# A change to a kernel

A Trainium2 kernel in Tile. Each change is traced through the code before it is run; then its result is given, and at the end why.

## The inputs

From the reference program:

~~~python
kernel_name = 'mk_gnn_preln_d1_gnn_r8_e49cb8'
_drawn_inputs = setup_inputs
def setup_inputs(seed: int=0):
    np.random.seed(seed)
    _w = jnp.asarray
    def _rec_inputs():
        import jax
        import jax.numpy as jnp
        _gk = jax.random.key(seed)
        x = -0.0003713 + 1 * jax.random.normal(jax.random.fold_in(_gk, 1), (6250, 256), jnp.float32)
        src = jax.random.randint(jax.random.fold_in(_gk, 2), (100000,), 0, 6250, jnp.int32)
        dst = jax.random.randint(jax.random.fold_in(_gk, 3), (100000,), 0, 6250, jnp.int32)
        _o = jnp.argsort(dst, stable=True)
        src = src[_o]
        dst = dst[_o]
        return (x, src, dst)
    x, src, dst = _rec_inputs()
    def _L0_gnn_setup():
        import jax, jax.numpy as jnp
        import numpy as np
        N = 6250
        E = 100000
        C = 256
        NOUT = 64
        NL = 4
        def _glorot(key, shape):
            fan_in, fan_out = (shape[-2], shape[-1])
            lim = np.sqrt(6.0 / (fan_in + fan_out)).astype(np.float32)
            return jax.random.uniform(key, shape, jnp.float32, -lim, lim)
        key = jax.random.key(seed)
        ks = jax.random.split(key, 16)
        inp = {'x': jax.random.normal(ks[0], (N, C), jnp.float32), 'src': jax.random.randint(ks[1], (E,), 0, N, jnp.int32), 'dst': jax.random.randint(ks[2], (E,), 0, N, jnp.int32), 'W1s': _glorot(ks[3], (NL - 1, C, C)), 'b1s': jax.random.normal(ks[4], (NL - 1, C), jnp.float32) * 0.01, 'W2s': _glorot(ks[5], (NL - 1, C, C)), 'b2s': jax.random.normal(ks[6], (NL - 1, C), jnp.float32) * 0.01, 'W3s': _glorot(ks[7], (NL - 1, C, C)), 'b3s': jax.random.normal(ks[8], (NL - 1, C), jnp.float32) * 0.01, 'cW1': _glorot(ks[9], (C, C)), 'cb1': jax.random.normal(ks[10], (C,), jnp.float32) * 0.01, 'cW2': _glorot(ks[11], (C, NOUT)), 'cb2': jax.random.normal(ks[12], (NOUT,), jnp.float32) * 0.01, 'cW3': _glorot(ks[13], (NOUT, C)), 'cb3': jax.random.normal(ks[14], (C,), jnp.float32) * 0.01}
        return inp
    _L0_gnn_all = _L0_gnn_setup()
    _L0_gnn_in = {k: v for k, v in _L0_gnn_all.items() if k in ('W1s', 'b1s', 'W2s', 'b2s', 'W3s', 'b3s', 'cW1', 'cb1', 'cW2', 'cb2', 'cW3', 'cb3')}
    del _L0_gnn_all
    return {'x': x, 'src': src, 'dst': dst, 'L0_gnn_W1s': _L0_gnn_in['W1s'], 'L0_gnn_b1s': _L0_gnn_in['b1s'], 'L0_gnn_W2s': _L0_gnn_in['W2s'], 'L0_gnn_b2s': _L0_gnn_in['b2s'], 'L0_gnn_W3s': _L0_gnn_in['W3s'], 'L0_gnn_b3s': _L0_gnn_in['b3s'], 'L0_gnn_cW1': _L0_gnn_in['cW1'], 'L0_gnn_cb1': _L0_gnn_in['cb1'], 'L0_gnn_cW2': _L0_gnn_in['cW2'], 'L0_gnn_cb2': _L0_gnn_in['cb2'], 'L0_gnn_cW3': _L0_gnn_in['cW3'], 'L0_gnn_cb3': _L0_gnn_in['cb3']}
def setup_inputs(seed=0):
    import zlib
    import numpy as np
    out = dict(_drawn_inputs(seed))
    spreads = {}
    factors = {'x': 36.531,
     'L0_gnn_b1s': 64.0,
     'L0_gnn_b2s': 39.015,
     'L0_gnn_b3s': 29.823,
     'L0_gnn_cb1': 200.0,
     'L0_gnn_cb2': 200.0,
     'L0_gnn_cb3': 200.0}
    for name, (base, spread) in spreads.items():
        noise = np.random.default_rng([zlib.crc32(name.encode()), seed]).standard_normal(out[name].shape)
        drawn = base * np.exp(spread * noise) if base else spread * noise
        out[name] = jnp.asarray(drawn.astype(out[name].dtype))
    for name, factor in factors.items():
        out[name] = (out[name] * factor).astype(out[name].dtype)
    return out
~~~

## The kernel

This version passes the check below. Parts that the changes do not touch are left out, as marked.

~~~python
from contextlib import ExitStack
import concourse.bass as bass
import concourse.tile as tile
from concourse import mybir
from concourse.masks import make_identity
from concourse._compat import with_exitstack
F32 = mybir.dt.float32
I32 = mybir.dt.int32
U8 = mybir.dt.uint8
F32R = mybir.dt.float32r
BF16 = mybir.dt.bfloat16
AF = mybir.ActivationFunctionType
OP = mybir.AluOpType
PSUM = bass.MemoryType.PSUM
DRAM = bass.MemoryType.DRAM
P = 128
# ... lines 17 to 36 left out
):
    nc = tc.nc
    N, C = x.shape
    (E,) = src.shape
    NLAYER = W1s.shape[0]
    NOUT = cW2.shape[1]
    EPS = 1e-5
    KC = C // P
    NT = -(-N // P)
    LAST = N - (NT - 1) * P
    EC = -(-E // P)
    NB = NT + 1
# ... lines 49 to 52 left out
    GN = 4
    groups = [(t, min(GN, NT - t)) for t in range(0, NT, GN)]
    const = ctx.enter_context(tc.tile_pool(name="const", bufs=1))
    dram = ctx.enter_context(tc.tile_pool(name="dram", bufs=1, space=DRAM))
    ident = const.tile([P, P], F32, name="ident")
    make_identity(nc, ident)
    iota_lo = const.tile([P, P], F32, name="iota_lo")
    nc.gpsimd.iota(iota_lo, pattern=[[1, P]], base=0, channel_multiplier=0,
                   allow_small_or_imprecise_dtypes=True)
# ... lines 62 to 69 left out
    slots = dram.tile([P * NSLOT, 1], I32, name="slots")
# ... lines 71 to 107 left out
    with tc.tile_pool(name="prep", bufs=1) as prep, tc.tile_pool(
        name="norm", bufs=2
    ) as norm, tc.tile_pool(
        name="prep_ps", bufs=2, space=PSUM
    ) as pps, tc.tile_pool(name="prep_ps1", bufs=1, space=PSUM) as pps1:
# ... lines 113 to 133 left out
        hi = prep.tile([P, EC], F32, name="hi")
# ... lines 135 to 145 left out
        nc.gpsimd.iota(before_i, pattern=[[1, P]], base=0, channel_multiplier=-1)
        before = prep.tile([P, P], F32, name="before")
        nc.vector.tensor_scalar(before, before_i, 0.0, None, op0=OP.is_gt)
        iota_t = prep.tile([P, NSLOT], F32, name="iota_t")
        nc.gpsimd.iota(iota_t, pattern=[[1, NSLOT]], base=0, channel_multiplier=0,
                       allow_small_or_imprecise_dtypes=True)
# ... lines 152 to 161 left out
        tiles = prep.tile([P, NB], F32, name="tiles")
# ... lines 163 to 165 left out
        base = prep.tile([P, NB], F32, name="base")
# ... lines 167 to 169 left out
        nc.tensor.matmul(prior, before, cnt, start=True, stop=True)
# ... lines 171 to 180 left out
        first = prep.tile([P, 1], F32, name="first")
# ... lines 182 to 192 left out
        for b in range(NB):
            run = pps.tile([P, EC], F32, name="run")
# ... lines 195 to 197 left out
        slot = prep.tile([P, EC], I32, name="slot")
        nc.vector.tensor_copy(slot, rank)
        lane = prep.tile([P, EC], I32, name="lane")
        nc.vector.tensor_scalar(lane, slot, P - 1, None, op0=OP.bitwise_and)
        nc.vector.tensor_scalar(slot, slot, 7, None, op0=OP.arith_shift_right)
        addr = prep.tile([P, EC], I32, name="addr")
        nc.vector.scalar_tensor_tensor(addr, lane, float(NSLOT), slot, op0=OP.mult, op1=OP.add)
        scatters = []
        for c in range(EC):
            st = nc.gpsimd.indirect_dma_start(
                out=slots[:, :],
                out_offset=bass.IndirectOffsetOnAxis(ap=addr[:, c:c + 1], axis=0),
                in_=packed[:, c:c + 1],
                in_offset=None,
            )
            tc.declare_no_dep(st.ins, group="scatter", reason="each edge has a slot of its own")
# ... lines 214 to 216 left out
        held = prep.tile([P, NSLOT], I32, name="held")
# ... lines 218 to 224 left out
        nc.vector.tensor_scalar(idx, held, 7, None, op0=OP.arith_shift_right)
        held_lo = prep.tile([P, NSLOT], I32, name="held_lo")
        nc.vector.tensor_scalar(held_lo, held, P - 1, None, op0=OP.bitwise_and)
# ... lines 228 to 234 left out
    def load_b(name, ap):
# ... lines 236 to 238 left out
        with nc.allow_non_contiguous_dma(reason="a bias, by partition"):
            nc.scalar.dma_start(out=t, in_=ap.rearrange("(k p) -> p k", p=p))
        return t
    def load_bcast(name, ap):
        t = wpool.tile([P, C], F32, name=name)
        nc.scalar.dma_start(out=t, in_=bass.AP(tensor=ap.tensor, offset=ap.offset,
# ... lines 245 to 247 left out
    for l in range(NLAYER):
# ... lines 249 to 259 left out
    hots = ctx.enter_context(tc.tile_pool(name="hots", bufs=AHEAD + 4))
    ps_e = ctx.enter_context(tc.tile_pool(name="ps_e", bufs=3, space=PSUM))
    ps_m = ctx.enter_context(tc.tile_pool(name="ps_m", bufs=5, space=PSUM))
    def aggregate(table):
        rows, hot, at = {}, {}, {}
        def ready(j):
            rows[j] = gath.tile([P, C], F32, name="rows")
            nc.gpsimd.indirect_dma_start(
                out=rows[j], out_offset=None, in_=table[:, :],
                in_offset=bass.IndirectOffsetOnAxis(ap=idx[:, j:j + 1], axis=0),
# ... lines 270 to 272 left out
        with tc.manual_schedule(engines={mybir.EngineType.DVE}):
            for j in range(AHEAD):
                ready(j)
            for j in range(NTILE):
                if j % GR == 0:
                    _, at = nc.values_load_multi_w_load_instructions(
# ... lines 279 to 285 left out
                dest = acc[:, bass.ds(at[j % GR], C)]
                nc.vector.tensor_tensor(dest, dest, sums, OP.add)
    def dense(hin, k, w, b, m, width, name):
# ... lines 289 to 291 left out
        for i in range(mc):
            ps = ps_m.tile([P, GN * P], F32, name="ps")
            for c in range(k):
                nc.tensor.matmul(ps[:mp, :width], w[:, c, i * P:i * P + mp], hin[:, c, :width],
                                 start=(c == 0), stop=(c == k - 1))
            nc.scalar.activation(ht[:mp, i, :width], ps[:mp, :width], AF.Relu, bias=b[:mp, i:i + 1])
        return ht
    def mlp(weights, mid, table):
        w1, b1, w2, b2, w3, b3 = weights
        for t0, n in groups:
            width = n * P
            ht = work.tile([P, KC, GN * P], F32, name="ht")
            for c in range(KC):
                ps = ps_m.tile([P, GN * P], F32, name="ps")
                for i in range(n):
                    nc.tensor.transpose(ps[:, i * P:(i + 1) * P],
                                        acc3[:, t0 + i, c * P:(c + 1) * P], ident)
                nc.vector.tensor_copy(ht[:, c, :width], ps[:, :width])
            h1 = dense(ht, KC, w1, b1, C, width, "h1")
            h2 = dense(h1, KC, w2, b2, mid, width, "h2")
            if table is None:
                xt = load_x(work, t0, n)
                nc.gpsimd.tensor_tensor(xt[:, :n, :], xt[:, :n, :],
                                        b3[:, None, :].to_broadcast([P, n, C]), OP.add)
                o = work.tile([P, GN, C], F32, name="o")
            for i in range(0, n, 2):
                m = min(2, n - i)
                ps = ps_m.tile([P, 2, C], F32, name="ps")
                for q in range(m):
                    cols = slice((i + q) * P, (i + q + 1) * P)
                    if table is None:
                        nc.tensor.matmul(ps[:, q, :], h2[:mid, 0, cols], w3, start=True, stop=True)
                    else:
                        for c in range(KC):
                            nc.tensor.matmul(ps[:, q, :], h2[:, c, cols], w3[:, c, :],
                                             start=(c == 0), stop=(c == KC - 1))
                if table is None:
                    nc.vector.tensor_tensor(o[:, i:i + m, :], ps[:, :m, :], xt[:, i:i + m, :], OP.add)
                else:
                    nc.vector.tensor_tensor(acc3[:, t0 + i:t0 + i + m, :], ps[:, :m, :],
                                            b3[:, None, :].to_broadcast([P, m, C]), OP.add)
# ... lines 333 to 336 left out
    for l in range(NLAYER):
        aggregate(tables[l])
        mlp(layers[l], C, tables[l + 1])
    aggregate(tables[NLAYER])
    mlp(head, NOUT, None)
@with_exitstack
def sorted_edges(
# ... lines 344 to 347 left out
    src: bass.AP,
    dst: bass.AP,
# ... lines 350 to 362 left out
):
    nc = tc.nc
    N, C = x.shape
    (E,) = src.shape
    NLAYER = W1s.shape[0]
    NOUT = cW2.shape[1]
    EPS = 1e-5
    KC = C // P
    NT = -(-N // P)
    LAST = N - (NT - 1) * P
    GD = 4
    NSUB = 2 * NT
    GSUB = 64 // GD
    HW = NT * GD
    W = 512
    AHEAD = 3
    BATCH = 4
    Q = P // 4
    TS = 9
    T = 2 * TS
    CUT = (3, 5)
    ROUNDS = [(3, 3), (4, 4), (0, 5), (1, 6), (2, 7), (None, 8)]
    EB = -(-E // P)
    NEAR = 11 * P
    EC = 892
    FULL = 112
    assert NSUB < P and FULL * EC < E <= FULL * EC + EC + 1
    gone = [(0, 4), (4, 4), (8, 4), (12, 4), (16, 3), (44, 4), (48, 1)]
    panels = [(19, 3), (22, 4), (26, 4), (30, 4), (34, 3), (37, 3), (40, 4), (44, 4)]
    S0 = 2 * panels[0][0]
    assert gone[-2] == panels[-1] and sorted(
        b + i for b, n in gone[:-2] + gone[-1:] + panels for i in range(n)) == list(range(NT))
    NQ = len(gone)
    PW = 4 * T
    left = [T * sum(n for _, n in gone[:q]) for q in range(NQ + 1)]
    const = ctx.enter_context(tc.tile_pool(name="const", bufs=1))
    dram = ctx.enter_context(tc.tile_pool(name="dram", bufs=1, space=DRAM))
    ps_g = ctx.enter_context(tc.tile_pool(name="ps_g", bufs=1, space=PSUM))
    ps_m = ctx.enter_context(tc.tile_pool(name="ps_m", bufs=2, space=PSUM))
    XY = const.tile([P, NT, 2 * C], F32R, name="XY")
    ident = const.tile([P, P], F32, name="ident")
    ident_r = const.tile([P, P], F32R, name="ident_r")
    clT = const.tile([P, 2, GSUB, NSUB - S0], BF16, name="clT")
    cT, loT = clT[:, 0], clT[:, 1]
    idx = const.tile([P, left[NQ]], I32, name="idx")
    rel = const.tile([P, left[NQ]], F32, name="rel")
    colf = const.tile([P, P], F32, name="colf")
# ... lines 410 to 412 left out
    tables = [dram.tile([N, C], F32, name=f"table{l}") for l in range(NLAYER + 1)]
    w31d = [dram.tile([P, (KC + 1) * C], F32, name=f"w31_{l}") for l in range(NLAYER)]
    mats = [dram.tile([P, n, NT * P], U8, name=f"mat{p}") for p, (_, n) in enumerate(panels)]
    def rows_io(ap, t0, n, sb, load):
        whole = n if t0 + n < NT or LAST == P else n - 1
        if whole:
            d = ap[t0 * P:(t0 + whole) * P, :].rearrange("(t p) c -> p t c", p=P)
            s = sb[:, :whole, :]
            nc.sync.dma_start(out=s if load else d, in_=d if load else s)
        if whole < n:
            for r0, r1 in ((0, LAST // 16 * 16), (LAST // 16 * 16, LAST)):
                d = ap[(t0 + whole) * P + r0:(t0 + whole) * P + r1, :]
                s = sb[r0:r1, whole, :]
                nc.sync.dma_start(out=s if load else d, in_=d if load else s)
# ... lines 427 to 431 left out
    def load_biases(pool):
        R = 3 * NLAYER + 2
# ... lines 434 to 441 left out
        bias = const.tile([P, KC, R], F32, name="bias")
        def turn():
            ps = ps_m.tile([P, W], F32, name="ps")
            for k in range(KC):
                nc.tensor.transpose(ps[:, k * R:(k + 1) * R], rows[:, k * P:(k + 1) * P],
                                    ident[:R, :R])
            nc.scalar.copy(bias, ps[:, :KC * R].rearrange("p (k r) -> p k r", k=KC))
        n = NLAYER + 1
        return turn, ([bias[:, :, l] for l in range(n)],
                      [bias[:, :, n + l] for l in range(NLAYER)] + [bias[:, :, R - 1]],
                      [bias[:, :, n + NLAYER + l] for l in range(NLAYER)])
    def fused(pool, w3_aps, w1_aps):
        loaded = []
        def load(l):
            if l < NLAYER:
                loaded.append((load_w("w3", w3_aps[l], pool, nc.scalar, bufs=2),
                               load_w("w1n", w1_aps[l], pool, nc.scalar, bufs=2)))
        load(0)
        load(1)
        yield
        for l in range(NLAYER):
            w3, w1 = loaded[l]
            w3t = pool.tile([P, KC, C], F32, name="w3t", bufs=1)
            for k in range(KC):
                ps = ps_m.tile([P, W], F32, name="ps")
                for i in range(KC):
                    nc.tensor.transpose(ps[:, i * P:(i + 1) * P], w3[:, i, k * P:(k + 1) * P],
                                        ident)
                nc.scalar.copy(w3t[:, k, :], ps[:, :C])
            b3b = pool.tile([P, KC, P], F32, name="b3b", bufs=1)
            nc.gpsimd.tensor_copy(b3b, b3[l][:, :, None].to_broadcast([P, KC, P]))
            yield
            w = pool.tile([P, KC + 1, C], F32, name="w31", bufs=1)
            for i in range(KC + 1):
                ps = ps_m.tile([P, W], F32, name="ps")
                for k in range(KC):
                    left = w3t[:, k, i * P:(i + 1) * P] if i < KC else b3b[:, k, :]
                    nc.tensor.matmul(ps[:, :C], left, w1[:, k, :], start=(k == 0),
                                     stop=(k == KC - 1))
                nc.scalar.copy(w[:, i, :], ps[:, :C])
# ... lines 482 to 500 stand in the diff
        ones = pool.tile([P, P], F32, name="ones", bufs=1)
        nc.vector.memset(ones, 1.0)
        edge = pool.tile([P, GSUB + 1], F32, name="edge", bufs=1)
        nc.gpsimd.iota(edge, pattern=[[-GD, GSUB + 1]], base=0, channel_multiplier=0,
                       allow_small_or_imprecise_dtypes=True)
        nc.gpsimd.tensor_scalar(edge, edge, 0.5, None, op0=OP.add)
        firsts = pool.tile([1, EB], F32, name="near", bufs=1)
        nc.vector.tensor_copy(firsts, firsts_i)
        half = pool.tile([P, 2], F32, name="half", bufs=1)
        junk = pool.tile([P, NEAR], BF16, name="junk", bufs=1)
        for h in range(2):
            e0, e1 = h * (EB // 2), EB // 2 if h == 0 else EB
            ps = ps_m.tile([P, W], F32, name="ps")
            nc.tensor.matmul(ps[:NSUB, :e1 - e0], ones[0:1, :NSUB], firsts[:, e0:e1],
                             start=True, stop=True)
            nc.vector.tensor_scalar(junk[:NSUB, e0:e1], ps[:NSUB, :e1 - e0], low[:NSUB, 0:1], None,
                                    op0=OP.is_lt, op1=OP.add, accum_out=half[:NSUB, h:h + 1])
        at = pool.tile([P, 1], F32, name="at_f", bufs=1)
        nc.vector.tensor_tensor(at[:NSUB], half[:NSUB, 0:1], half[:NSUB, 1:2], OP.add)
        nc.vector.tensor_scalar(at[:NSUB], at[:NSUB], -1.0, float(P), op0=OP.add, op1=OP.mult)
# ... lines 521 to 531 stand in the diff
            nc.gpsimd.iota(place_i[:, q, :], pattern=[[1, PW]], base=T * b, channel_multiplier=-TS)
# ... lines 533 to 569 stand in the diff
        nc.vector.tensor_copy(both[:NSUB, 0:1], first[:NSUB, 0:1])
        nc.vector.tensor_copy(both[:NSUB, 1:2], low[:NSUB])
        nc.vector.tensor_scalar(some[:NSUB], place_i[:NSUB], float(TS - 1), None, op0=OP.is_le)
        nc.vector.scalar_tensor_tensor(sel[:NSUB], place_i[:NSUB], 0.0, some[:NSUB],
                                       op0=OP.is_ge, op1=OP.mult)
        ps = ps_m.tile([P, W], F32, name="ps")
        for q in range(NQ):
            nc.tensor.matmul(ps[:PW, 2 * q:2 * q + 2], sel[:NSUB, q, :], both[:NSUB, :],
                             start=True, stop=True)
        spread = pool.tile([P, NQ, 2], F32, name="spread", bufs=1)
        nc.vector.tensor_copy(spread[:PW], ps[:PW, :2 * NQ].rearrange("p (q t) -> p q t", t=2))
        part = pool.tile([P, NQ], F32, name="part", bufs=1)
        nc.vector.scalar_tensor_tensor(part[:PW], spread[:PW, :, 1], float(-T), spread[:PW, :, 0],
                                       op0=OP.mult, op1=OP.add)
        for q, (b, _) in enumerate(gone):
            nc.vector.tensor_scalar(part[:PW, q:q + 1], part[:PW, q:q + 1], place[:PW, 0:1],
                                    float(T * P * b), op0=OP.add, op1=OP.add)
        skip = pool.tile([P, NQ], F32, name="skip", bufs=1)
        nc.vector.tensor_scalar(skip[:PW], part[:PW], float(E - P), None, op0=OP.min)
        from_i = pool.tile([P, NQ], I32, name="from_i", bufs=1)
        nc.vector.tensor_copy(from_i[:PW], skip[:PW])
        nc.vector.tensor_tensor(skip[:PW], part[:PW], skip[:PW], OP.subtract)
        base = pool.tile([P, NQ], F32, name="base", bufs=1)
        nc.vector.tensor_scalar(base[:PW], spread[:PW, :, 1], -1.0, None, op0=OP.add)
        gds = pool.tile([P, 2, NQ, P], I32, name="near_i", bufs=1)
        gd, gs = gds[:, 0], gds[:, 1]
        for q, (_, n) in enumerate(gone):
            for w, e in ((gd, dst), (gs, src)):
                nc.gpsimd.indirect_dma_start(
                    out=w[:n * T, q, :], out_offset=None, in_=e.rearrange("(o e) -> o e", o=1),
                    in_offset=bass.IndirectOffsetOnAxis(ap=from_i[:n * T, q:q + 1], axis=1),
                )
# ... lines 602 to 634 stand in the diff
                                    op0=OP.subtract)
            nc.vector.scalar_tensor_tensor(fd[:n * T, q, :], colf[:n * T], skip[:n * T, q:q + 1],
                                           fd[:n * T, q, :], op0=OP.is_ge, op1=OP.mult)
            nc.scalar.copy(fs[:n * T, q, :], gs[:n * T, q, :])
        for t, o in ((fd, rel), (fs, idx)):
            ps = ps_m.tile([P, W], F32, name="ps")
            for q, (_, n) in enumerate(gone):
                nc.tensor.transpose(ps[:, left[q]:left[q + 1]], t[:n * T, q, :],
                                    ident[:n * T, :n * T])
            if o is rel:
                nc.vector.tensor_scalar(o, ps[:, :left[NQ]], -1.0, None, op0=OP.add)
# ... lines 646 to 658 stand in the diff
        nc.vector.tensor_scalar(wrong[:NSUB, 2:3], less[:NSUB, GSUB:], float(NEAR), None,
                                op0=OP.is_ge)
        nc.vector.scalar_tensor_tensor(wrong[:NSUB, 2:3], first[:NSUB, GSUB:], float(E),
                                       wrong[:NSUB, 2:3], op0=OP.is_lt, op1=OP.mult)
        nc.vector.tensor_scalar(size[:NSUB, 0:1], less[:NSUB, GSUB:], less[:NSUB, 0:1],
                                float(TS * P), op0=OP.subtract, op1=OP.is_gt)
        nc.vector.tensor_scalar(size[:NSUB, 1:2], less[:NSUB, Q // GD:Q // GD + 1],
                                less[:NSUB, 0:1], float(CUT[1] * P), op0=OP.subtract, op1=OP.is_gt)
        nc.vector.tensor_scalar(size[:NSUB, 2:3], less[:NSUB, Q // GD:Q // GD + 1],
                                less[:NSUB, 0:1], float(CUT[0] * P), op0=OP.subtract, op1=OP.is_lt)
        nc.vector.tensor_reduce(wrong[:NSUB, 3:4], size[:NSUB, 0:3], axis=mybir.AxisListType.X,
                                op=OP.max)
        bad = ps_m.tile([P, W], F32, name="ps")
        nc.tensor.matmul(bad[:1, :4], ones[:, 0:1], wrong, start=True, stop=True)
        total = pool.tile([1, 1], F32, name="total", bufs=1)
        nc.vector.tensor_reduce(total, bad[:1, :4], axis=mybir.AxisListType.X, op=OP.add)
        nc.vector.tensor_scalar(good, total, 0.0, None, op0=OP.is_equal)
        yield
    def normed(pool, ps_t, ps_z):
        G = 6
        w1 = load_w("w1_0", W1s[0], pool, nc.scalar, bufs=1)
        mv = pool.tile([P, NT, nc.vector.BN_AGGR_DIM], F32, name="mv", bufs=1)
        rstd = pool.tile([P, NT], F32, name="rstd", bufs=1)
        shift = pool.tile([P, NT], F32, name="shift", bufs=1)
        xs, h, ht, zp, zs = {}, {}, {}, {}, {}
        pairs = [(i, min(2, NT - i)) for i in range(0, NT, 2)]
        def load(t0):
            n = min(G, NT - t0)
            xs[t0] = pool.tile([P, G, C], F32, name="xs", bufs=4)
            if t0 + n == NT and LAST < P:
                nc.gpsimd.memset(xs[t0][:, n - 1, :], 0.0)
            rows_io(x, t0, n, xs[t0], True)
        def moments(s):
            i0, n = pairs[s]
            for i in range(i0, i0 + n):
                stats = pool.tile([P, nc.vector.BN_STATS_DIM], F32, name="stats", bufs=4)
                nc.vector.bn_stats(stats, xs[i // G * G][:, i % G, :])
                nc.vector.bn_aggr(mv[:, i, :], stats)
            if (i0 + n) % G == 0 or i0 + n == NT:
                t0 = (i0 + n - 1) // G * G
                std = pool.tile([P, G], F32, name="std", bufs=2)
                m = i0 + n - t0
                nc.scalar.activation(std[:, :m], mv[:, t0:t0 + m, 1], AF.Sqrt, bias=eps)
                nc.vector.reciprocal(rstd[:, t0:t0 + m], std[:, :m])
                nc.vector.scalar_tensor_tensor(shift[:, t0:t0 + m], mv[:, t0:t0 + m, 0], -1.0,
                                               rstd[:, t0:t0 + m], op0=OP.mult, op1=OP.mult)
        def scale(s):
            i0, n = pairs[s]
            h[s] = pool.tile([P, 2, C], F32, name="h", bufs=2)
            for i in range(i0, i0 + n):
                nc.scalar.activation(h[s][:, i - i0, :], xs[i // G * G][:, i % G, :], AF.Relu,
                                     bias=shift[:, i:i + 1], scale=rstd[:, i:i + 1])
        def turn(s):
            n = pairs[s][1]
            hs = h.pop(s)
            pt = ps_t.tile([P, W], F32, name="agg")
            for c in range(KC):
                for i in range(n):
                    nc.tensor.transpose(pt[:, (c * 2 + i) * P:(c * 2 + i + 1) * P],
                                        hs[:, i, c * P:(c + 1) * P], ident)
            ht[s] = pool.tile([P, KC, 2 * P], F32, name="ht", bufs=2)
            nc.scalar.copy(ht[s][:, :, :n * P],
                           pt.rearrange("p (c n) -> p c n", c=KC)[:, :, :n * P])
        def times(s):
            n = pairs[s][1]
            t = ht.pop(s)
            zp[s] = ps_z.tile([P, W], F32, name="bp")
            for i in range(n):
                for c in range(KC):
                    nc.tensor.matmul(zp[s][:, i * C:(i + 1) * C], t[:, c, i * P:(i + 1) * P],
                                     w1[:, c, :], start=(c == 0), stop=(c == KC - 1))
        def high(s):
# ... lines 731 to 737 stand in the diff
            nc.vector.tensor_tensor(XY[:, i0:i0 + n, C:],
                                    zp.pop(s)[:, :n * C].rearrange("p (i c) -> p i c", c=C),
                                    XY[:, i0:i0 + n, :C].bitcast(F32), OP.subtract)
        def keep(s):
            i0, n = pairs[s]
            rows_io(tables[0], i0, n, zs.pop(s), False)
        for t0 in range(0, 4 * G, G):
            load(t0)
        yield
        for s in range(G):
# ... lines 748 to 759 stand in the diff
            name="ps_t", bufs=2, space=PSUM
        ) as ps_t, tc.tile_pool(name="ps_z", bufs=2, space=PSUM) as ps_z:
            looked = look(prep)
            next(looked)
            rows = normed(prep, ps_t, ps_z)
            next(rows)
            make_identity(nc, ident)
            nc.vector.tensor_copy(ident_r, ident)
            nc.vector.memset(eps, EPS)
            turn_biases, (b1, b2, b3) = load_biases(prep)
            ahead_w = fused(prep, [W3s[l] for l in range(NLAYER)],
                            [W1s[l + 1] for l in range(NLAYER - 1)] + [cW1])
            next(ahead_w)
            next(looked)
            for t, n, b in ((cols, HW, 1), (lanes, P, 0), (colf, P, 0)):
                nc.gpsimd.iota(t, pattern=[[1, n]], base=b, channel_multiplier=0,
                               allow_small_or_imprecise_dtypes=True)
# ... lines 777 to 788 stand in the diff
        work = ctx.enter_context(tc.tile_pool(name="work", bufs=1))
        mat = {}
        weights = {}
        def load_weights(l):
            w2 = load_w("w2", W2s[l] if l < NLAYER else cW2, work, nc.sync)
            if l < NLAYER:
                w3 = work.tile([P, KC + 1, C], F32, name="w3")
                nc.sync.dma_start(out=w3.rearrange("p k c -> p (k c)"), in_=w31d[l])
            else:
                w3 = late.tile([NOUT, C], F32, name="cw3", bufs=1)
                nc.sync.dma_start(out=w3, in_=cW3)
                row = late.tile([P, C], F32, name="cb3r", bufs=1)
                nc.sync.dma_start(out=row, in_=bass.AP(tensor=cb3.tensor, offset=cb3.offset,
                                                       ap=[[0, P], [1, C]]))
                w3 = (w3, row)
            weights[l] = w2, w3
        batches = [(p, s, q0) for p, (b0, n) in enumerate(panels)
                   for s in range(2 * b0, 2 * (b0 + n)) for q0 in range(0, GSUB, BATCH)]
        hot = {}
        pairs = {}
        def pair(hots, k):
            if k < len(batches):
                s = batches[k][1]
                pairs[s] = hots.tile([P, 2, GSUB, 2], BF16, name="pairs", bufs=3)
                nc.scalar.copy(pairs[s], clT[:, :, :, s - S0, None].to_broadcast([P, 2, GSUB, 2]))
        def one_hot(o, values, which, n):
            shape = [P, BATCH, n // 2, 2]
            nc.vector.tensor_tensor(
                o.rearrange("p q (n t) -> p q n t", t=2),
                values.rearrange("p (n t) -> p n t", t=2)[:, None, :, :].to_broadcast(shape),
                which[:, :, None, :].to_broadcast(shape), OP.is_equal)
        def low_hot(hots, k):
            if k < len(batches):
                p, s, q0 = batches[k]
                lo = hots.tile([P, BATCH, P], BF16, name="lo", bufs=2)
                one_hot(lo, lanes, pairs[s][:, 1, q0:q0 + BATCH, :], P)
                hot[k] = [lo]
        def high_hot(hots, k):
            if k < len(batches):
                p, s, q0 = batches[k]
                hi = hots.tile([P, BATCH, HW], BF16, name="hi", bufs=2)
                one_hot(hi, cols, pairs[s][:, 0, q0:q0 + BATCH, :], HW)
                hot[k].append(hi)
        def build(hots, ats, ps_b):
            each = GSUB // BATCH
# ... lines 834 to 837 left out
            for k, (p, s, q0) in enumerate(batches):
                i, half = divmod(s - 2 * panels[p][0], 2)
                if half == 0 and q0 == 0:
                    at = ats.tile([P, NT, P], U8, name="at", bufs=2)
                lo, hi = hot.pop(k)
                if q0 == 0:
                    pair(hots, k + each)
                for q in range(0, BATCH, 2):
# ... lines 846 to 849 left out
                    bp = ps_b.tile([P, W], F32, name="bp")
                    for m in range(2):
                        nc.tensor.matmul(bp[:, m * HW:(m + 1) * HW], lo[:, q + m, :],
                                         hi[:, q + m, :], start=True, stop=True)
                    d = half * 64 + (q0 + q) * GD
                    o = at[:, :, d:d + 2 * GD].rearrange("p h (i d) -> p h i d", i=2)
                    v = bp[:, :2 * HW].rearrange("p (i h d) -> p h i d", i=2, d=GD)
                    step += 1
                    if step % 4:
                        nc.scalar.copy(o, v)
                    else:
                        nc.vector.tensor_copy(o, v)
                    if half and q0 + q + 2 == GSUB:
                        own = at[:, panels[p][0] + i, :]
                        nc.vector.tensor_tensor(own, own, ident, OP.add)
                        nc.sync.dma_start(out=mats[p][:, i, :], in_=at.rearrange("p h d -> p (h d)"))
                    yield
        CH = 7
        def fetch(l, p):
            n = panels[p][1]
            c = len(mat.setdefault((l, p), [])) * P
            at = chunks.tile([P, 4, CH * P], U8, name="at", bufs=5)
            nc.sync.dma_start(out=at[:, :n, :], in_=mats[p][:, :, c:c + CH * P])
            mat[l, p].extend(at[:, :n, j * P:(j + 1) * P] for j in range(CH))
# ... lines 874 to 876 left out
        def tick():
            now[0] += 1
            run = [f for t, f in due if t <= now[0]]
            due[:] = [(t, f) for t, f in due if t > now[0]]
            for f in run:
# ... lines 882 to 884 left out
        def split(j, m, z):
            nc.scalar.copy(XY[:, j:j + m, :C], z[:, :m, :])
            later(1, lambda: nc.vector.tensor_tensor(XY[:, j:j + m, C:], z[:, :m, :],
                                                     XY[:, j:j + m, :C].bitcast(F32), OP.subtract))
        def reload(l, j):
            if (l, j) in used and (l, j) in kept and l < NLAYER:
# ... lines 891 to 907 left out
        def mlp(l, b0, n, h1, hurry):
            w = n * P
            end = l == NLAYER
# ... lines 911 to 915 left out
            def second(i):
                if i == 0:
                    h2.append(work.tile([P, KC, W], F32, name="h2"))
                ps = ps_m.tile([P, W], F32, name="ps")
                for c in range(KC):
                    nc.tensor.matmul(ps[:mp, :w], weights[l][0][:, c, i * P:i * P + mp],
                                     h1[:, c, :w], start=(c == 0), stop=(c == KC - 1))
                later(2, lambda: nc.scalar.activation(h2[0][:mp, i, :w], ps[:mp, :w], AF.Relu,
                                                      bias=b2[l][:mp, i:i + 1]))
            def third(i):
                m = min(2, n - i)
                w3 = weights[l][1]
                if end:
# ... lines 929 to 932 left out
                    nc.vector.tensor_tensor(xt[:, :m, :], xt[:, :m, :],
                                            w3[1][:, None, :].to_broadcast([P, m, C]), OP.add)
                ps = ps_m.tile([P, W], F32, name="ps")
                for q in range(m):
                    nodes = slice((i + q) * P, (i + q + 1) * P)
                    o = ps[:, q * C:(q + 1) * C]
# ... lines 939 to 944 left out
                v = ps[:, :m * C].rearrange("p (q c) -> p q c", c=C)
                if end:
                    z = late.tile([P, 2, C], F32, name="z", bufs=2)
                    later(2, lambda: nc.vector.tensor_tensor(z[:, :m, :], v, xt[:, :m, :], OP.add))
# ... lines 949 to 951 left out
                later(2, lambda: nc.vector.tensor_tensor(
                    z[:, :m, :], v, w3[:, KC:, :].to_broadcast([P, m, C]), OP.add))
                def store():
# ... lines 955 to 962 left out
                    if sum(1 for k, _ in kept if k == l) == NT:
# ... lines 964 to 966 left out
            def at(t, fn):
                due.append((t, fn))
            for i in range(-(-mid // P)):
                at(start + i, lambda i=i: second(i))
            for i in range(0, n, 2):
                at(start + 5 - hurry + i // 2, lambda i=i: third(i))
        class Gathered:
            def __init__(self, l):
                self.l, self.sent, self.done = l, 0, 0
                self.first = None
# ... lines 977 to 980 left out
                self.alone = {b + i for b, n, i, _ in self.blocks}
# ... lines 982 to 985 left out
                for _, rounds in self.visits:
# ... lines 987 to 990 left out
            def begin(self, t):
                self.first = when[t] + LEAD
                self.pace = (when[self.end] - self.first) / (self.upto[-1] - self.upto[1])
            def send(self, upto):
                while self.sent < min(upto, self.n):
                    g, rounds = self.visits[self.sent]
                    for k in self.tiles(rounds):
                        for h in range(2):
# ... lines 999 to 1001 left out
                            nc.gpsimd.indirect_dma_start(
                                out=t, out_offset=None, in_=tables[self.l][:, :],
                                in_offset=bass.IndirectOffsetOnAxis(ap=idx[:, o:o + 1], axis=0),
                            )
                    self.sent += 1
            def advance(self):
                if self.first is None:
                    return
                self.send(self.done + ahead[self.l > 0])
                while self.done < self.n and when[min(now[0], len(units))] >= self.first + (
                        self.upto[self.done + 1] - self.upto[1]) * self.pace:
                    self.add()
                    self.send(self.done + ahead[self.l > 0])
            def one_hots(self, v):
# ... lines 1016 to 1018 left out
                for r in rounds:
                    hot = work.tile([P, 2, 2, Q], F32, name="hot", bufs=6)
                    for i, k in enumerate(ROUNDS[r]):
                        if k is not None:
                            self.hots[r, i] = hot[:, i, :, :]
                            nc.vector.tensor_tensor(
                                hot[:, i, :, :],
                                colf[:, None, i * Q:(i + 1) * Q].to_broadcast([P, 2, Q]),
                                rel[:, o + k:o + k + TS + 1:TS, None].to_broadcast([P, 2, Q]),
                                OP.is_equal)
            def add(self):
                v = self.done
                g, rounds = self.visits[v]
                b, n, i, _ = self.blocks[g]
                if rounds[0] == 0:
                    self.sums = ps_g.tile([P, W], F32, name="sums")
# ... lines 1035 to 1038 left out
                    used.add((self.l, b + i, 0))
                    if (self.l, b + i, 1) in used:
                        used.add((self.l, b + i))
# ... lines 1042 to 1058 left out
            def finish(self, b, n, g, sums):
                u = work.tile([P, C], F32, name="u", bufs=1)
                later(1, lambda: nc.scalar.copy(u, sums[:, :C]))
                if g == 0:
                    self.h1 = work.tile([P, KC, W], F32, name="h1", bufs=2)
                h1 = self.h1
                def turn():
# ... lines 1066 to 1071 left out
                    if i == 1 or g == n - 1:
                        for c in range(KC):
                            nc.scalar.activation(h1[:, c, (g - i) * P:(g + 1) * P],
                                                 self.pt[:, c, :(i + 1) * P], AF.Relu,
                                                 bias=b1[self.l][:, c:c + 1])
# ... lines 1077 to 1088 left out
        for l, p, _ in units:
# ... lines 1090 to 1113 left out
        def product(l, p, ps_a, beside):
# ... lines 1115 to 1141 left out
            for c in range(KC):
# ... lines 1143 to 1145 left out
                else:
                    nc.scalar.activation(h1[:, c, :w], agg[c][:, :w], AF.Relu,
                                         bias=b1[l][:, c:c + 1])
# ... lines 1149 to 1159 left out
        chunks = ctx.enter_context(tc.tile_pool(name="chunks", bufs=1))
        with tc.tile_pool(name="hots", bufs=1) as hots, tc.tile_pool(
            name="ats", bufs=1
        ) as ats, tc.tile_pool(name="rings", bufs=AHEAD + 2) as rings, tc.tile_pool(
            name="gath", bufs=24
        ) as gath, tc.tile_pool(
            name="ps_a", bufs=2, space=PSUM
        ) as ps_a, tc.tile_pool(name="ps_b", bufs=2, space=PSUM) as ps_b:
# ... lines 1168 to 1241 left out
~~~

## The check

Each version is built for the chip and then run in the instruction-level simulator with its race detector on. The run must end, and the outputs must be finite and agree with the reference within bounds. A version can fail by a data race, a semaphore race, a deadlock, NaN or inf, wrong values, a read of memory that it has not written, or a refusal by the build. The simulator fills memory that was never written with NaN and refuses most reads of bytes that still belong to an earlier tile. Tile gives a tile its slot at its first write; tiles of one tag take their slots in the order in which the code first writes them, while other ready work may be reordered; a deadlock over slots is found when the kernel is built.

## Change 1, to the kernel above

~~~diff
--- before.py
+++ after.py
@@ -482,19 +482,26 @@
             nc.sync.dma_start(out=w31d[l], in_=w.rearrange("p k c -> p (k c)"))
             load(l + 2)
             yield
+    split_e = dram.tile([E + P, 2], F32, name="split_e")
     def look(pool):
-        firsts_i = pool.tile([1, EB], I32, name="near_i", bufs=1)
+        firsts_i = pool.tile([1, EB], I32, name="hi", bufs=1)
         with nc.allow_non_contiguous_dma(reason="each tile's first destination"):
             nc.sync.dma_start(out=firsts_i, in_=bass.AP(tensor=dst.tensor, offset=dst.offset,
                                                         ap=[[0, 1], [P, EB]]))
         FAR = 1 << 20
-        run = pool.tile([P, EC + 1], I32, name="run", bufs=1)
-        nc.gpsimd.memset(run, FAR)
+        REST = E - FULL * EC
+        early = pool.tile([P, GSUB * P * 2], F32, name="wds", bufs=1)
+        run = early[:, :EC + 1].bitcast(I32)
+        srcs = early[:, P * 8:P * 8 + EC].bitcast(I32)
+        two = early[:, P * 16:P * 16 + 2 * EC].rearrange("p (e t) -> p e t", t=2)
+        nc.gpsimd.memset(run[96:, :], FAR)
+        nc.gpsimd.memset(srcs[96:, :], 0)
+        for w, e, n in ((run, dst, EC + 1), (srcs, src, EC)):
+            nc.sync.dma_start(out=w[:FULL, :], in_=bass.AP(tensor=e.tensor, offset=e.offset,
+                                                           ap=[[EC, FULL], [1, n]]))
+            nc.sync.dma_start(out=w[FULL:FULL + 1, :REST],
+                              in_=e[FULL * EC:E].rearrange("(o e) -> o e", o=1))
         yield
-        nc.sync.dma_start(out=run[:FULL, :], in_=bass.AP(tensor=dst.tensor, offset=dst.offset,
-                                                         ap=[[EC, FULL], [1, EC + 1]]))
-        nc.sync.dma_start(out=run[FULL:FULL + 1, :E - FULL * EC],
-                          in_=dst[FULL * EC:E].rearrange("(o e) -> o e", o=1))
         low = pool.tile([P, 1], F32, name="low", bufs=1)
         nc.gpsimd.iota(low, pattern=[[0, 1]], base=0, channel_multiplier=64,
                        allow_small_or_imprecise_dtypes=True)
@@ -521,11 +528,31 @@
         nc.vector.tensor_scalar(at[:NSUB], at[:NSUB], 0.0, float(E - NEAR), op0=OP.max, op1=OP.min)
         at_i = pool.tile([P, 1], I32, name="at_i", bufs=1)
         nc.vector.tensor_copy(at_i[:NSUB], at[:NSUB])
+        U = FULL + 1
+        hi4 = pool.tile([P, EC], I32, name="near", bufs=1)
+        low4 = pool.tile([P, EC], I32, name="junk2", bufs=1)
+        lane = pool.tile([P, EC], I32, name="junk", bufs=1)
+        nc.vector.tensor_scalar(lane[:U], srcs[:U], P - 1, None, op0=OP.bitwise_and)
+        nc.vector.tensor_scalar(hi4[:U], srcs[:U], 5, ~3, op0=OP.arith_shift_right,
+                                op1=OP.bitwise_and)
+        nc.vector.tensor_scalar(low4[:U], run[:U, :EC], GD - 1, None, op0=OP.bitwise_and)
+        nc.vector.scalar_tensor_tensor(two[:U, :, 0], low4[:U], 1.0, hi4[:U],
+                                       op0=OP.add, op1=OP.add)
+        nc.scalar.copy(two[:U, :, 1], lane[:U])
+        wrong = pool.tile([P, 4], F32, name="wrong", bufs=1)
+        nc.vector.memset(wrong, 0.0)
+        down = pool.tile([P, EC], F32, name="junk2", bufs=1)
+        nc.vector.tensor_tensor(down, run[:, 1:EC + 1], run[:, :EC], OP.is_lt)
+        nc.vector.tensor_reduce(wrong[:, 0:1], down, axis=mybir.AxisListType.X, op=OP.max)
         near_i = pool.tile([P, NEAR], I32, name="near_i", bufs=1)
         nc.gpsimd.indirect_dma_start(
             out=near_i[:NSUB, :], out_offset=None, in_=dst.rearrange("(o e) -> o e", o=1),
             in_offset=bass.IndirectOffsetOnAxis(ap=at_i[:NSUB, 0:1], axis=1),
         )
+        nc.scalar.dma_start(out=split_e[:FULL * EC, :].rearrange("(p e) t -> p (e t)", p=FULL),
+                            in_=two[:FULL].rearrange("p e t -> p (e t)"))
+        nc.scalar.dma_start(out=split_e[FULL * EC:, :].rearrange("(p e) t -> p (e t)", p=1),
+                            in_=two[FULL:U, :REST + P, :].rearrange("p e t -> p (e t)"))
         yield
         place_i = pool.tile([P, NQ, PW], I32, name="hi", bufs=1)
         for q, (b, _) in enumerate(gone):
@@ -533,37 +560,42 @@
         place = pool.tile([P, 1], F32, name="place", bufs=1)
         nc.gpsimd.iota(place, pattern=[[0, 1]], base=0, channel_multiplier=P,
                        allow_small_or_imprecise_dtypes=True)
-        node = pool.tile([P, GSUB], F32, name="node", bufs=1)
-        nc.gpsimd.iota(node, pattern=[[GD, GSUB]], base=0, channel_multiplier=64,
-                       allow_small_or_imprecise_dtypes=True)
         yield
         near = pool.tile([P, NEAR], F32, name="near", bufs=1)
         nc.vector.tensor_scalar(near[:NSUB], near_i[:NSUB], low[:NSUB, 0:1], None, op0=OP.subtract)
         less = pool.tile([P, GSUB + 1], F32, name="less", bufs=1)
+        junk = pool.tile([P, NEAR], BF16, name="junk", bufs=1)
         junk2 = pool.tile([P, NEAR], BF16, name="junk2", bufs=1)
+        starts = pool.tile([NSUB, GSUB], I32, name="starts", bufs=1)
+        wds = pool.tile([P, GSUB, P, 2], F32, name="wds", bufs=1)
+        def windows(q0, q1):
+            nc.vector.tensor_scalar(starts[:, q0:q1], less[:NSUB, q0:q1], at[:NSUB, 0:1], 2.0,
+                                    op0=OP.add, op1=OP.mult)
+            for q in range(q0, q1):
+                nc.gpsimd.indirect_dma_start(
+                    out=wds[:NSUB, q, :, :].rearrange("p e t -> p (e t)"), out_offset=None,
+                    in_=split_e.rearrange("(o e) t -> o (e t)", o=1),
+                    in_offset=bass.IndirectOffsetOnAxis(ap=starts[:, q:q + 1], axis=1),
+                )
         DV = 11
-        for q in range(GSUB + 1):
-            if q < DV:
+        for q0, q1, a0, a1 in ((0, 4, 11, 13), (4, 8, 13, 15), (8, 11, 15, 17)):
+            for q in range(a0, a1):
+                nc.scalar.activation(junk2[:NSUB], near[:NSUB], AF.Sign, bias=edge[:NSUB, q:q + 1],
+                                     accum_out=less[:NSUB, q:q + 1])
+            for q in range(q0, q1):
                 nc.vector.tensor_scalar(junk[:NSUB], near[:NSUB], float(GD * q), None,
                                         op0=OP.is_lt, op1=OP.add, accum_out=less[:NSUB, q:q + 1])
-            else:
-                nc.scalar.activation(junk2[:NSUB], near[:NSUB], AF.Sign, bias=edge[:NSUB, q:q + 1],
-                                     accum_out=less[:NSUB, q:q + 1])
+            if q1 < DV:
+                windows(q0, q1)
                 yield
         nc.vector.tensor_scalar(less[:NSUB, DV:], less[:NSUB, DV:], -0.5, float(NEAR // 2),
                                 op0=OP.mult, op1=OP.add)
+        windows(8, GSUB)
         first = pool.tile([P, GSUB + 1], F32, name="first", bufs=1)
         nc.vector.tensor_scalar(first[:NSUB], less[:NSUB], at[:NSUB, 0:1], None, op0=OP.add)
-        starts = pool.tile([NSUB, GSUB], I32, name="starts", bufs=1)
-        nc.vector.tensor_scalar(starts, first[:NSUB, :GSUB], float(E - P), None, op0=OP.min)
-        wd = pool.tile([P, GSUB, P], I32, name="wd", bufs=1)
-        ws = pool.tile([P, GSUB, P], I32, name="ws", bufs=1)
-        for q in range(GSUB):
-            for w, e in ((wd, dst), (ws, src)):
-                nc.gpsimd.indirect_dma_start(
-                    out=w[:NSUB, q, :], out_offset=None, in_=e.rearrange("(o e) -> o e", o=1),
-                    in_offset=bass.IndirectOffsetOnAxis(ap=starts[:, q:q + 1], axis=1),
-                )
+        size = pool.tile([P, GSUB], F32, name="size", bufs=1)
+        nc.vector.tensor_tensor(size[:NSUB], less[:NSUB, 1:], less[:NSUB, :GSUB], OP.subtract)
+        yield
         both = pool.tile([P, 2], F32, name="both", bufs=1)
         sel = pool.tile([P, NQ, PW], F32, name="near_i", bufs=1)
         some = pool.tile([P, NQ, PW], F32, name="rel", bufs=1)
@@ -602,33 +634,20 @@
         yield
         H = GSUB // 4
         for q0 in range(0, GSUB, H):
-            cut = slice(q0, q0 + H)
             r = pool.tile([P, H, P], F32, name="rel", bufs=1)
-            f = pool.tile([P, H, P], F32, name="f", bufs=1)
-            hi = pool.tile([P, H, P], I32, name="hi", bufs=1)
-            nc.vector.tensor_tensor(r[:NSUB], wd[:NSUB, cut, :],
-                                    node[:NSUB, cut, None].to_broadcast([NSUB, H, P]), OP.subtract)
-            nc.vector.tensor_scalar(hi[:NSUB], ws[:NSUB, cut, :], 5, ~3, op0=OP.arith_shift_right,
-                                    op1=OP.bitwise_and)
-            nc.vector.scalar_tensor_tensor(f[:NSUB], r[:NSUB], 1.0, hi[:NSUB],
-                                           op0=OP.add, op1=OP.add)
-            nc.vector.scalar_tensor_tensor(f[:NSUB], r[:NSUB], 0.0, f[:NSUB],
-                                           op0=OP.is_ge, op1=OP.mult)
-            nc.vector.scalar_tensor_tensor(r[:NSUB], r[:NSUB], float(GD - 1), f[:NSUB],
-                                           op0=OP.is_le, op1=OP.mult)
-            hi = pool.tile([P, H, P], I32, name="hi", bufs=1)
-            nc.vector.tensor_scalar(hi[:NSUB], ws[:NSUB, cut, :], P - 1, None, op0=OP.bitwise_and)
-            nc.scalar.copy(f[:NSUB], hi[:NSUB])
-            for t, o in ((r, cT), (f, loT)):
-                for i in range(0, H, 4):
-                    ps = ps_m.tile([P, W], F32, name="ps")
-                    for k in range(4):
-                        nc.tensor.transpose(ps[:, k * NSUB:(k + 1) * NSUB], t[:NSUB, i + k, :],
-                                            ident[:NSUB, :NSUB])
-                    nc.scalar.copy(o[:, q0 + i:q0 + i + 4, :],
-                                   ps[:, :4 * NSUB].rearrange("p (q s) -> p q s", q=4)[:, :, S0:])
+            for k in range(H):
+                nc.vector.scalar_tensor_tensor(
+                    r[:NSUB, k, :], colf[:NSUB], size[:NSUB, q0 + k:q0 + k + 1],
+                    wds[:NSUB, q0 + k, :, 0], op0=OP.is_lt, op1=OP.mult)
+            for t, o in ((r, cT), (wds[:, q0:q0 + H, :, 1], loT)):
+                ps = ps_m.tile([P, W], F32, name="ps")
+                for k in range(H):
+                    nc.tensor.transpose(ps[:, k * NSUB:(k + 1) * NSUB], t[:NSUB, k, :],
+                                        ident[:NSUB, :NSUB])
+                nc.scalar.copy(o[:, q0:q0 + H, :],
+                               ps[:, :H * NSUB].rearrange("p (q s) -> p q s", q=H)[:, :, S0:])
             yield
-        fd = pool.tile([P, NQ, P], F32, name="wd", bufs=1)
+        fd = pool.tile([P, NQ, P], F32, name="wds", bufs=1)
         fs = pool.tile([P, NQ, P], F32, name="near", bufs=1)
         for q, (_, n) in enumerate(gone):
             nc.vector.tensor_scalar(fd[:n * T, q, :], gd[:n * T, q, :], base[:n * T, q:q + 1], None,
@@ -646,13 +665,6 @@
             else:
                 nc.vector.tensor_copy(o, ps[:, :left[NQ]])
         yield
-        wrong = pool.tile([P, 4], F32, name="wrong", bufs=1)
-        nc.vector.memset(wrong, 0.0)
-        down = pool.tile([P, EC], F32, name="near", bufs=1)
-        nc.vector.tensor_tensor(down, run[:, 1:EC + 1], run[:, :EC], OP.is_lt)
-        nc.vector.tensor_reduce(wrong[:, 0:1], down, axis=mybir.AxisListType.X, op=OP.max)
-        size = pool.tile([P, GSUB], F32, name="size", bufs=1)
-        nc.vector.tensor_tensor(size[:NSUB], less[:NSUB, 1:], less[:NSUB, :GSUB], OP.subtract)
         nc.vector.tensor_scalar(size[:NSUB], size[:NSUB], float(P), None, op0=OP.is_gt)
         nc.vector.tensor_reduce(wrong[:NSUB, 1:2], size[:NSUB], axis=mybir.AxisListType.X,
                                 op=OP.max)
@@ -731,7 +743,7 @@
             i0, n = pairs[s]
             v = zp[s][:, :n * C].rearrange("p (i c) -> p i c", c=C)
             nc.scalar.copy(XY[:, i0:i0 + n, :C], v)
-            zs[s] = pool.tile([P, 2, C], F32, name="zs", bufs=2)
+            zs[s] = pool.tile([P, 2, C], F32, name="zs", bufs=3)
             nc.scalar.copy(zs[s][:, :n, :], v)
         def low(s):
             i0, n = pairs[s]
@@ -748,12 +760,12 @@
             moments(s)
         yield
         for s in range(len(pairs) + 5):
-            if s % (G // 2) == 0 and s and s * 2 + 3 * G < NT:
-                load(s * 2 + 3 * G)
             for lag, f in ((3, high), (0, scale), (1, turn), (2, times), (-G, moments), (3, low),
                            (5, keep)):
                 if 0 <= s - lag < len(pairs) and (f is not moments or s - lag >= G):
                     f(s - lag)
+            if s % (G // 2) == G // 2 - 1 and (s + 1) * 2 + 3 * G < NT:
+                load((s + 1) * 2 + 3 * G)
             yield
     with tc.manual_schedule():
         with tc.tile_pool(name="prep", bufs=2) as prep, tc.tile_pool(
@@ -777,12 +789,10 @@
             next(looked)
             next(rows)
             turn_biases()
-            for _ in range(2 * NLAYER):
-                next(looked)
-                next(ahead_w)
-            next(looked)
+            for _ in ahead_w:
+                pass
             for i, _ in enumerate(rows):
-                if i >= 4 and i % 4 == 0:
+                if i < 3 or i % 2 == 0:
                     next(looked, None)
             for _ in looked:
                 pass
~~~

### Trace

1. The diff, hunk by hunk.
- Hunk 1: new DRAM tile `split_e` [E+P, 2]; `firsts_i` moves to tag "hi"; `early` (tag "wds", bufs 1) holds `run`, `srcs`, `two`; memsets cover partitions 96 to 127 only; the loads move before the first yield.
- Hunk 2: `hi4` ("near"), `low4` ("junk2"), `lane` ("junk"), writes of `two`; `wrong` and `down` ("junk2") move up; two stores into `split_e`.
- Hunk 3: `node`, `wd`, `ws` go; new `junk`, `wds`, `windows`; the count loop is regrouped with 2 yields in place of 6; `starts` and `size` move up.
- Hunk 4: `r` is built from `wds` and `size`; the transposes read `wds` strided; `fd` takes tag "wds".
- Hunks 5 to 8: old block removed; `zs` bufs 3; `load` moves behind the stages; the driver is reordered.

2. Layout of `early`. GSUB = 16, so 4096 words. `run` is 0..892, `srcs` 1024..1915, `two` 2048..3831: disjoint and inside. REST = 100000 − 112·892 = 96, U = 113. DMAs fill partitions 0..111 whole and partition 112 for 96 columns; the memsets fill 96..127, so `down`, which reads all 128 partitions of `run`, finds every byte written. The last `dst` element read for partitions 0..111 is 111·892+892 = 99904 < E. The loads overlap the memsets on 96..112 inside one tile, a write-after-write that Tile orders.

3. `split_e`. Store one covers rows 0..99903; store two covers 99904..100127, 224 = REST + P rows, from `two[112, :224]`, written by the `[:U]` operations. A window starts at row `less + at`. With `at` ≤ E − NEAR and `less` ≤ NEAR the start is at most E, so the last row read is E+127, the last row of the tile. The factor 2.0 turns rows into elements, at most 200000, exact in fp32. The gathers name the whole of `split_e`, so both stores precede them. The bound holds without the old `min`.

4. Are the starts final when read? `windows(0,4)` and `windows(4,8)` read VectorE counts already made. `windows(8, GSUB)` reads columns 8..15 and stands after the rescale of `less[:NSUB, DV:]`; columns 11..16 are all written by then (11-12, 13-14, 15-16). All 16 windows are written on partitions 0..97, and later reads use `[:NSUB]`.

5. Values. Old: (src>>5 & ~3) + (dst − node) + 1 where 0 ≤ dst − node ≤ 3. `node` = 64p + 4q is a multiple of 4, so dst − node = dst & 3 inside the group. With sorted `dst` the group's edges are the first `size` positions of the window, which `colf < size` selects, the same operand form as the `is_ge` line on `fd`. The padding rows have lane 0 and a finite first value, and are masked. `size` is overwritten by `is_gt` only after the H loop. `colf` is traced after the second `next(looked)`, long before this loop. The two formulas agree.

6. One-slot tags, in write order.
- "near": `firsts` (last read by the two matmuls), `hi4`, `near`, `fs`. `hi4` is last read by the write of `two`.
- "junk": old `junk` (only written), `lane`, new `junk`. `lane` is last read by `nc.scalar.copy(two[:U, :, 1], lane[:U])`; the redefinition `junk = pool.tile(...)` keeps the stale tile from being touched.
- "junk2": `low4`, `down`, `junk2`; each is dead before the next is written.
- "hi": `firsts_i`, read once by `tensor_copy(firsts, firsts_i)`, then `place_i`.
- "near_i": `near_i`, `sel`, `gds`. "rel": `some`, then `r`.
- "wds": `early`, `wds`, `fd`. The last readers of `early` are `down` and the two stores, all traced before the first gather; `fd` follows the last transpose of `wds`.
No tile is used after its successor's first write.

7. Can the queues close a cycle under `manual_schedule`? On GpSimd the `place_i` iota waits for the `firsts` copy, which needs only the first Sync load. The gathers wait for stores on the ScalarE queue, which wait for VectorE and ScalarE writes traced earlier. Every slot wait in step 6 points back in trace order, so in-order queues carry no cycle.

8. `xs`, bufs 4, NT = 49, 25 pairs. Loads 0, 6, 12, 18 come first. New rule: s = 2 loads 24, s = 5 loads 30, s = 8 loads 36, s = 11 loads 42, s = 14 gives 48 < 49 and loads 48, s = 17 gives 54, none. Load 24 needs the slot of `xs[0]`, last read by `scale(2)` in the same trip, before the load. `moments(s+6)` first reads tile 24 at s = 6 and tile 48 at s = 18, both after their loads. `keep(s−5)` on the Sync queue comes before the load of the same trip; its writer `high` does not depend on the later load. `zs`: written at lag 3, stored at lag 5, so `high(s−3)` runs with pairs s−5 and s−4 still live: three slots, which bufs 3 now gives.

9. Driver. `next(looked)` three times reaches the yield after `place`. `ahead_w` is exhausted after `turn_biases()`, so `b3` is filled. The remaining yields are consumed by the loop on `rows` and the final `for _ in looked`; `next(looked, None)` tolerates the end. `ps_m` (2 slots) is shared: each `ps` in `look` is read before its yield, leaving none open across generators.

10. Space per partition. Removed: "run" 3572, "wd" 8192, "ws" 8192, "f" 2048, "node" 64 = 22068 bytes. Added: "wds" 16384, one `zs` slot 2048 = 18432. "junk" and "junk2" grow from 2816 to 3568 each, +1504. Net −2132. PSUM: 4·98 = 392 ≤ 512 columns, one bank as before.

11. Operands. The bitwise operations are int32 in and out, with the same immediates as the removed lines. `starts` takes an fp32 product into int32, as the removed `min` line did, with a pointer scalar starting at partition 0 like its input. The memsets start at partition 96, a quadrant start, 32 partitions. The transposes read fp32 from SBUF with element step 2, starting at word offset 1, aligned to the element size; the Trainium skill, "SBUF — State Buffer", asks only for that alignment and for partitions from dim 0, both met. `down` reads two SBUF inputs from partition 0. The gather output `p (e t)` is 256 contiguous words. How the builder treats stores into a DRAM tile ahead of an indirect read is not printed; the `tables` gathers have the same form, and step 3 shows the whole tile is named.

12. Weighing. No step leads to a certain failure. The riskiest new access is the gather from `split_e` into the slot that `early` held; it is closed by the second store, `split_e[FULL * EC:, :]` from `two[FULL:U, :REST + P, :]`, which fills the tail to row E+127, and by both stores being the last readers of `early`. Remaining risk lies in the builder's acceptance of the strided transpose and in ordering among views of `early`. The version should pass.

Verdict before the run: it passes the check (chance of passing: 72 in 100).

### Result

The version passed the check. It also gave the right result on a Trainium2 chip.

## Why change 1 passed

A near version deadlocked:

~~~text
DeadlockException: Deadlock detected!
Tile ps_259 (needed by I-260, InstMatmult from kernel.py::468) is waiting for a slot of tag 'ps' (without tag= or offset=, a tile's tag is its name) of pool 'ps_m' (bufs=2); all of that tag's slots are held by ps_250, ps_255.
Tile junk_176 (needed by I-177, InstTensorScalarPtr from kernel.py::535) is waiting for a slot of tag 'junk' (without tag= or offset=, a tile's tag is its name) of pool 'prep' (bufs=1); all of that tag's slots are held by junk_161.
If the tiles on a line above must be live at the same time, raise bufs= for their tag or give some of them another tag.
  line 1247, in kernel: with tile.TileContext(nc) as tc:
~~~

From that version to this one:

~~~diff
--- before.py
+++ after.py
@@ -565,4 +565,5 @@
         nc.vector.tensor_scalar(near[:NSUB], near_i[:NSUB], low[:NSUB, 0:1], None, op0=OP.subtract)
         less = pool.tile([P, GSUB + 1], F32, name="less", bufs=1)
+        junk = pool.tile([P, NEAR], BF16, name="junk", bufs=1)
         junk2 = pool.tile([P, NEAR], BF16, name="junk2", bufs=1)
         starts = pool.tile([NSUB, GSUB], I32, name="starts", bufs=1)
~~~

The weakest place was the one-slot tag "junk". The change puts `lane = pool.tile([P, EC], I32, name="junk", bufs=1)` between the first `junk` and the count loop, which also writes `junk[:NSUB]`. The message gives the wait: a tile waits for a slot of its tag. Tile frees a holder's slot only after its last access.

In the near version the count loop still wrote the first tile. So junk_176 (`lane`: line 535, the source of I-177, is `nc.vector.tensor_scalar(lane[:U], srcs[:U], P - 1, ...)`) waited for junk_161, whose last writes are traced later on VectorE. The deadlock shows that those writes did not pass the blocked one; the code stands under `tc.manual_schedule()`, whose ordering rule is not printed. The ps_259 line is likely a consequence: the ScalarE copies that free ps_250 and ps_255 are traced behind `nc.scalar.copy(two[:U, :, 1], lane[:U])`. The build found the cycle, so no program existed.

The added `junk = pool.tile([P, NEAR], BF16, name="junk", bufs=1)` binds the count loop to a third tile. The first tile now ends at the two `is_lt` counts into `half`, and `lane` ends at its ScalarE copy, so each holder is finished before its successor's first write. Before the change, one `junk` served both loops safely because no other printed tile took that tag.

The trace in hindsight. Step 6 decided it, naming the `junk` redefinition; step 7 added the queue order, resting on an assumed meaning of `manual_schedule`.

Step 10, "Net −2132", is false: tag "hi" grows from 2048 to 3128 bytes (`firsts_i`, 782·4), so the net is −1052 before padding.

Step 11, "same immediates as the removed lines", is false for `low4`: the mask `GD - 1` = 3 is new.

Step 11 rested on unprinted builder behaviour for the `split_e` stores. The pass and the chip result settle that doubt, the strided transpose and the ordering among views of `early`, for these inputs.

To carry over. When a change gives a new tile an existing bufs=1 tag, list every access to the earlier holder's variable, writes to scratch outputs included, and check that none is traced after the new tile's first write.
